# A change to a kernel

A Trainium2 kernel in Tile for eight cores. Each change is traced through the code before it is run; then its result is given, and at the end why.

## The inputs

From the reference program:

~~~python
kernel_name = 'mk_perceiver_d1_seqx_r4_bc1ea7'
~~~

The reference program's inputs, by name, type and shape, before any split over the cores:

~~~text
x: bfloat16 [32, 64, 256]
ctx_768: bfloat16 [32, 1601, 192]
L0_xattn_w_q: bfloat16 [256, 1024]
L0_xattn_w_kv: bfloat16 [192, 2048]
L0_xattn_w_out: bfloat16 [1024, 256]
L0_xattn_b_out: bfloat16 [256]
L0_attn_time_decay: bfloat16 [256]
L0_attn_time_first: bfloat16 [256]
L0_attn_time_mix_key: bfloat16 [1, 1, 256]
L0_attn_time_mix_value: bfloat16 [1, 1, 256]
L0_attn_time_mix_receptance: bfloat16 [1, 1, 256]
L0_attn_Wk: bfloat16 [256, 256]
L0_attn_Wv: bfloat16 [256, 256]
L0_attn_Wr: bfloat16 [256, 256]
L0_attn_Wo: bfloat16 [256, 256]
L0_attn_bo: bfloat16 [256]
L0_ffn_w1: bfloat16 [256, 1024]
L0_ffn_b1: bfloat16 [1024]
L0_ffn_w2: bfloat16 [1024, 256]
L0_ffn_b2: bfloat16 [256]
~~~

## The kernel

This version passes the check below.

~~~python
import concourse.bass as bass
from concourse import mybir
BF = mybir.dt.bfloat16
F32 = mybir.dt.float32
ACTF = mybir.ActivationFunctionType
ALU = mybir.AluOpType
NB = 4
NT = 1601
W = 1664
SLOTS = ([0, 1, 2, 3], [4, 5, 6], [7, 8, 9], [10, 11, 12])
EPS = 1e-5
RB = NB
L_LO = 1e-25
L_HI = 1e30
def input_shard_spec():
    ax = ("core_a", "core_b", "hbm")
    return {"x": (ax, None, None), "ctx_768": (ax, None, None)}
def kernel(tc, ins, outs):
    nc = tc.nc
    out = outs[0]
    x = ins["x"]
    ctx = ins["ctx_768"]
    w_q, w_kv, w_o = ins["L0_xattn_w_q"], ins["L0_xattn_w_kv"], ins["L0_xattn_w_out"]
    with tc.sbuf_pool(name="const", bufs=1) as cp, tc.sbuf_pool(name="work", bufs=2) as wp, \
            tc.psum_pool(name="pss", bufs=2) as pss, tc.psum_pool(name="psx", bufs=4) as psx, \
            tc.manual_schedule():
        def ct(shape, dt, name):
            return cp.tile(shape, dt, name=name)
        xt = ct([128, 2, 256], BF, "xt")
        wq = ct([128, 2, 1024], BF, "wq")
        wkT = ct([128, 8, 256], BF, "wkT")
        wv = ct([128, 2, 1024], BF, "wv")
        wo = ct([128, 8, 256], BF, "wo")
        w1 = ct([128, 2, 1024], BF, "w1")
        w2 = ct([128, 8, 256], BF, "w2")
        CT = ct([128, 3, NB, W + 16], BF, "CT")
        cn = ct([128, NB, 13, 194], BF, "cn")
        rw = ct([18, 128], BF, "rw")
        vec = ct([128, 18], F32, "vec")
        identb = ct([128, 128], BF, "identb")
        epst = ct([128, 1], F32, "epst")
        x3T = ct([128, 2, 128], BF, "x3T")
        x2T = ct([128, 2, 128], BF, "x2T")
        x2b = ct([128, 256], F32, "x2b")
        hT0 = ct([128, 8, 128], BF, "hT0")
        er = ct([128, 2, 128], F32, "er")
        sc = [ct([128, 4, 65], F32, f"sc{o}") for o in range(2)]
        nd = [ct([128, 4, 64], F32, f"nd{o}") for o in range(2)]
        q1 = [ct([128, 128], F32, f"q1{o}") for o in range(2)]
        wz = ct([128, 512], BF, "wz")
        CTs = ct([128, 3, W + 16], BF, "CTs")
        cns = ct([128, 13, 194], BF, "cns")
        qTs = ct([128, 8, 64], BF, "qTs")
        oTs = ct([128, 8, 64], BF, "oTs")
        bo1 = ct([128, 256], BF, "bo1")
        bo2 = ct([128, 256], BF, "bo2")
        bo3 = ct([128, 256], BF, "bo3")
        rT = {n: ct([128, 2, 256], BF, "rT" + n) for n in ("k", "v", "r", "o")}
        rA = {n: ct([128, 2, 256], BF, "rA" + n) for n in ("k", "v", "r")}
        rB = {n: ct([128, 2, 256], BF, "rB" + n) for n in ("k", "v", "r")}
        td = ct([128, 2], F32, "td")
        etf = ct([128, 2], F32, "etf")
        omm = ct([128, 6], F32, "omm")
        D0 = ct([128, 2, 4, 65], F32, "D0")
        D1 = ct([128, 2, 4, 65], F32, "D1")
        xnT = ct([128, 2, 2, 65], BF, "xnT")
        onb = [ct([128, 2, 256], BF, f"on{i}") for i in range(6)]
        xlT = ct([128, 2, 256], BF, "xlT")
        qT = ct([128, 8, 256], BF, "qT")
        oT = ct([128, 8, 256], BF, "oT")
        mine = [ct([128, 256], BF, "mine0"), ct([128, 256], BF, "mine1")]
        Lall = ct([128, 32], F32, "Lall")
        flg = ct([1, 1], mybir.dt.int32, "flg")
        mz = ct([128, 128], BF, "mz")
        onesT = ct([128, 2, 128], BF, "onesT")
        xf = x[:, :, :].rearrange("b q f -> (b q) f")
        wqv = w_q[:, :].rearrange("(t p) f -> p t f", p=128)
        def load_ct(b, r0, rows):
            src = bass.AP(ctx[:, :, :].tensor, (b * NT + r0) * 192, [[192, rows], [1, 384]])
            nc.sync.dma_start_transpose(out=CT[:, :, b, 16 + r0:16 + r0 + rows], in_=src)
        def load_cn(b, i0, i1, eng=None):
            (eng or nc.sync).dma_start(out=cn[:, b, i0:i1, 0:192], in_=ctx[b, i0 * 128:i1 * 128, :].rearrange("(i p) c -> p i c", p=128))
        nc.scalar.preload_act_table_set("natural_log_exp_and_others")
        nc.sync.dma_start(out=xt[:], in_=xf.rearrange("(t p) f -> p t f", p=128))
        nc.scalar.dma_start(out=wq[:, :, 0:256], in_=wqv[:, :, 0:256])
        nc.sync.dma_start_transpose(out=wkT[:, 0:2, 0:192], in_=w_kv[:, 0:256])
        load_ct(0, 0, 512)
        nc.vector.memset(CT[:, :, :, 1616:1680], 0.0)
        nc.gpsimd.memset(wz[:], 0.0)
        nc.gpsimd.memset(identb[:], 0.0)
        nc.gpsimd.affine_select(out=identb[:], in_=identb[:], compare_op=ALU.not_equal, fill=1.0, base=0,
                                pattern=[[-1, 128]], channel_multiplier=1)
        nc.gpsimd.memset(epst[:], EPS)
        load_cn(0, 0, 4, nc.gpsimd)
        load_cn(0, 4, 7, nc.gpsimd)
        nc.gpsimd.memset(cn[:, :, :, 192:194], 1.0)
        nc.gpsimd.memset(cn[64:128, :, 12, :], 0.0)
        nc.gpsimd.memset(cn[64:65, :, 12, 192:193], 1.0)
        with nc.allow_non_contiguous_dma(reason="one row of the context per batch, transposed"):
            nc.scalar.dma_start(out=CT[:, 2, :, 15:16], in_=ctx[:, 0:1, 64:192].rearrange("b o c -> c b o"))
            nc.scalar.dma_start(out=CT[64:128, 1, :, 15:16], in_=ctx[:, 0:1, 0:64].rearrange("b o c -> c b o"))
            nc.scalar.dma_start(out=wq[:, :, 256:512], in_=wqv[:, :, 256:512])
            load_ct(0, 512, 384)
            load_ct(0, 896, 384)
            nc.sync.dma_start_transpose(out=wkT[:, 2:4, 0:192], in_=w_kv[:, 256:512])
            load_ct(0, 1280, 320)
            nc.sync.dma_start(out=CT[:, 0, :, 1616:1617], in_=ctx[:, 1600:1601, 0:128].rearrange("b o c -> c b o"))
            nc.sync.dma_start(out=CT[0:64, 1, :, 1616:1617], in_=ctx[:, 1600:1601, 128:192].rearrange("b o c -> c b o"))
            load_cn(0, 7, 10)
            load_cn(0, 10, 12)
        nc.sync.dma_start(out=cn[0:64, :, 12, 0:192], in_=ctx[:, 1536:1600, :].rearrange("b p c -> p b c"))
        nc.sync.dma_start(out=cn[64:65, :, 12, 0:192], in_=ctx[:, 1600:1601, :].rearrange("b p c -> p b c"))
        def load_vecs():
            for i, (nm, n) in enumerate((("L0_ffn_b1", 8), ("L0_attn_time_decay", 2), ("L0_attn_time_first", 2),
                                         ("L0_attn_time_mix_key", 2), ("L0_attn_time_mix_value", 2),
                                         ("L0_attn_time_mix_receptance", 2))):
                r0 = (0, 8, 10, 12, 14, 16)[i]
                src = ins[nm]
                src = src[:] if len(src.shape) == 1 else src[0, 0, :]
                nc.sync.dma_start(out=rw[r0:r0 + n, :], in_=src.rearrange("(a p) -> a p", p=128))
        def load_b(b):
            load_ct(b, 0, 1600)
            load_cn(b, 0, 12)
        def load_w():
            for nm in ("k", "v", "r", "o"):
                nc.sync.dma_start_transpose(out=rT[nm][:], in_=ins["L0_attn_W" + nm][:, :])
            nc.sync.dma_start(out=wo[:], in_=w_o[:, :].rearrange("(t p) f -> p t f", p=128))
            nc.sync.dma_start(out=bo1[:], in_=ins["L0_xattn_b_out"][:].partition_broadcast(128))
            nc.sync.dma_start(out=bo2[:], in_=ins["L0_attn_bo"][:].partition_broadcast(128))
        def load_w2():
            nc.sync.dma_start(out=bo3[:], in_=ins["L0_ffn_b2"][:].partition_broadcast(128))
            nc.sync.dma_start(out=w1[:], in_=ins["L0_ffn_w1"][:, :].rearrange("(t p) f -> p t f", p=128))
            nc.sync.dma_start(out=w2[:], in_=ins["L0_ffn_w2"][:, :].rearrange("(t p) f -> p t f", p=128))
        nc.sync.dma_start_transpose(out=wkT[:, 4:8, 0:192], in_=w_kv[:, 512:1024])
        nc.sync.dma_start(out=wq[:, :, 512:1024], in_=wqv[:, :, 512:1024])
        nc.sync.dma_start(out=wv[:, 0, :], in_=w_kv[0:128, 1024:2048])
        nc.sync.dma_start(out=wv[0:64, 1, :], in_=w_kv[128:192, 1024:2048])
        load_vecs()
        load_b(1)
        def rstd(rs, mv):
            nc.scalar.activation(rs, mv[:, 1:2], ACTF.Ln, bias=epst[:])
            nc.scalar.activation(rs, rs, ACTF.Exp, scale=-0.5)
        def layernorm(dst, src):
            st = wp.tile([128, 6], F32, name="st")
            mv = wp.tile([128, 2], F32, name="mv")
            rs = wp.tile([128, 1], F32, name="rs")
            nc.vector.bn_stats(st[:], src)
            nc.vector.bn_aggr(mv[:], st[:])
            rstd(rs[:], mv)
            nc.vector.tensor_scalar(out=dst, in0=src, scalar1=mv[:, 0:1], scalar2=rs[:], op0=ALU.subtract, op1=ALU.mult)
        def bank(name="x"):
            return psx.tile([128, 512], F32, name=name, tag="x")
        def bankb():
            return psx.tile([128, 1024], BF, name="xb", tag="x")
        def ln_x0():
            xn = [wp.tile([128, 256], BF, name=f"xn0{t}", bufs=1) for t in range(2)]
            mv = [wp.tile([128, 2], F32, name=f"mv0{t}", bufs=1) for t in range(2)]
            rs = [wp.tile([128, 1], F32, name=f"rs0{t}", bufs=1) for t in range(2)]
            for t in range(2):
                st = wp.tile([128, 6], F32, name="st")
                nc.vector.bn_stats(st[:], xt[:, t, :])
                nc.vector.bn_aggr(mv[t][:], st[:])
                rstd(rs[t][:], mv[t])
            return xn, mv, rs
        def ln_norm(a, t):
            xn, mv, rs = a
            nc.vector.tensor_scalar(out=xn[t][:], in0=xt[:, t, :], scalar1=mv[t][:, 0:1], scalar2=rs[t][:],
                                    op0=ALU.subtract, op1=ALU.mult)
        def ln_t(a, t):
            ps = bankb()
            v = ps[:, 0:256].rearrange("p (f q) -> p f q", f=2)
            for f in range(2):
                nc.tensor.transpose(v[:, f], a[0][t][:, f * 128:(f + 1) * 128], identb[:])
            nc.vector.tensor_copy(xlT[:, :, t * 128:(t + 1) * 128], v)
        def q_first(t):
            cs = slice(t * 128, t * 128 + 128)
            for m in range(2):
                ps = bank()
                for f in range(2):
                    nc.tensor.matmul(ps[:, 0:128], wq[:, f, m * 128:(m + 1) * 128], xlT[:, f, cs], start=(f == 0), stop=(f == 1))
                (nc.vector.tensor_copy if m == 0 else nc.scalar.copy)(qT[:, m, cs], ps[:, 0:128])
        def q_part(k):
            ps = bank()
            v = ps[:].rearrange("p (m q) -> p m q", m=2)
            for m in range(2):
                for f in range(2):
                    nc.tensor.matmul(v[:, m], wq[:, f, (2 * k + m) * 128:(2 * k + m + 1) * 128], xlT[:, f, :],
                                     start=(f == 0), stop=(f == 1))
            nc.vector.tensor_copy(qT[:, 2 * k:2 * k + 2, :], v)
        QP = {}
        def q_abs(b, k, eng="dve"):
            qp = wp.tile([128, 3, 2, 128], BF, name="qp", bufs=3)
            QP[(b, k)] = qp
            pa, pb = bank(), bank()
            va = pa[:, 0:384].rearrange("p (j c) -> p j c", j=3)
            vb = pb[:, 0:384].rearrange("p (j c) -> p j c", j=3)
            for pi in range(2):
                pair = 2 * k + pi
                for j in range(3):
                    for (v, r) in ((va, 0), (vb, 64)):
                        nc.tensor.matmul(v[:, j, pi * 64:(pi + 1) * 64], wkT[r:r + 64, pair, j * 64:j * 64 + 128],
                                         (qTs[r:r + 64, pair, :] if b == RB else qT[r:r + 64, pair, b * 64:(b + 1) * 64]),
                                         start=True, stop=True)
            if eng == "act":
                for j in range(3):
                    nc.vector.tensor_copy(qp[:, j, 0, :], va[:, j])
                    nc.scalar.copy(qp[:, j, 1, :], vb[:, j])
            else:
                nc.vector.tensor_copy(qp[:, :, 0, :], va)
                nc.vector.tensor_copy(qp[:, :, 1, :], vb)
        SP = {}
        MR = {}
        def row_max(b, k):
            qp = QP[(b, k)]
            mr = wp.tile([128, 2, 128], BF, name="mr", bufs=1)
            for h in range(2):
                mx = wp.tile([128, 4], F32, name="mx")
                for c in range(4):
                    w = 512 if c < 3 else NT - 1536
                    ps = bank()
                    for j in range(3):
                        c0 = 16 + c * 512 - (1 if j == 1 else 0)
                        nc.tensor.matmul(ps[:, 0:w], qp[0:64, j, h, :], CTs[0:64, (0, 2, 1)[j], c0:c0 + w],
                                         start=(j == 0), stop=(j == 2))
                    nc.vector.tensor_reduce(out=mx[:, c:c + 1], in_=ps[:, 0:w], op=ALU.max, axis=mybir.AxisListType.X)
                m1 = wp.tile([128, 1], F32, name="m1")
                nc.vector.tensor_reduce(out=m1[:], in_=mx[:], op=ALU.max, axis=mybir.AxisListType.X)
                for c in (0, 64):
                    nc.vector.tensor_scalar(out=mz[:, c:c + 1], in0=m1[:], scalar1=-1.0, scalar2=None, op0=ALU.mult)
                ps = bankb()
                nc.tensor.transpose(ps[:, 0:128], mz[:], identb[:])
                nc.vector.tensor_copy(mr[:, h, :], ps[:, 0:128])
            MR[(b, k)] = mr
        def s_mm(pv, bk, off, h0, h1, t, b, k):
            r = 64 * bk
            guard = b == RB
            qp = QP[(b, k)]
            res = []
            for j in range(3):
                blk = (0, 2, 1)[j]
                c0 = 16 + t * 128 - (1 if (j == 1 or (bk == 1 and j == 2)) else 0)
                stat = CTs[r:r + 64, blk, c0:c0 + 128] if guard else CT[r:r + 64, blk, b, c0:c0 + 128]
                res.append((pv[bk][:, off:off + (h1 - h0) * 128], stat,
                            qp[r:r + 64, j, h0:h1, :], j == 0, j == 2 and not guard))
            if guard:
                res.append((pv[bk][:, off:off + (h1 - h0) * 128], onesT[r:r + 64, 1 if t == 12 else 0, :],
                            MR[(b, k)][r:r + 64, h0:h1, :], False, True))
            return res
        def emit_s(n):
            b, k, s = n // 16, (n // 4) % 4, n % 4
            ts = SLOTS[s]
            if b == RB:
                ps = (bank("psA"), bank("psB"))
                pv = [t_[:] for t_ in ps]
            else:
                ps = pss.tile([128, 2, 512], F32, name="ps", tag="s")
                pv = [ps[:, 0], ps[:, 1]]
            la = s_mm(pv, 0, 0, 0, 2, ts[0], b, k)
            lb = s_mm(pv, 1, 0, 0, 2, ts[1], b, k)
            if s == 0:
                la += s_mm(pv, 0, 256, 0, 2, ts[2], b, k)
                lb += s_mm(pv, 1, 256, 0, 2, ts[3], b, k)
                w = 512
            else:
                la += s_mm(pv, 0, 256, 0, 1, ts[2], b, k)
                lb += s_mm(pv, 1, 256, 1, 2, ts[2], b, k)
                w = 384
            for a, bb in zip(la, lb):
                for (o, l, rr, st, sp) in (a, bb):
                    nc.tensor.matmul(o, l, rr, start=st, stop=sp)
            P = wp.tile([128, 2, 512], BF, name="P", bufs=3)
            if b == RB:
                for i in range(2):
                    nc.scalar.activation(P[:, i, 0:w], pv[i][:, 0:w], ACTF.Exp, scale=0.125)
            else:
                nc.scalar.activation(P[:, :, 0:w], ps[:, :, 0:w], ACTF.Exp, scale=0.125)
            SP[n] = P
        ACC = {}
        def emit_pv(n):
            b, k, s = n // 16, (n // 4) % 4, n % 4
            ts = SLOTS[s]
            if s == 0:
                ACC[(b, k)] = (bank("accA"), bank("accB"))
            acc = ACC[(b, k)]
            P = SP.pop(n)
            if s == 0:
                units = [(ts[i], h, i % 2, (i // 2) * 256 + h * 128) for i in range(4) for h in range(2)]
            else:
                units = [(ts[i], h, i, h * 128) for i in range(2) for h in range(2)]
                units += [(ts[2], h, h, 256) for h in range(2)]
            for i, (t, h, bk, col) in enumerate(units):
                for half in range(2):
                    r = 64 * half
                    nc.tensor.matmul(acc[half][:, h * 256:h * 256 + 193], P[r:r + 64, bk, col:col + 128],
                                     (cns[r:r + 64, t, 0:193] if b == RB else cn[r:r + 64, b, t, 0:193]), start=(s == 0 and i == 0),
                                     stop=(s == 3 and i >= len(units) - 2), skip_group_check=True)
        ON = {}
        def evac(b, k):
            pa, pb = ACC.pop((b, k))
            va = pa[:].rearrange("p (h c) -> p h c", h=2)[:, :, 0:193]
            vb = pb[:].rearrange("p (h c) -> p h c", h=2)[:, :, 0:193]
            ua = wp.tile([128, 2, 193], F32, name="ua")
            u = wp.tile([128, 2, 193], F32, name="u")
            rl = wp.tile([128, 2, 1], F32, name="rl")
            on = onb[(b * 4 + k) % 6]
            nc.vector.tensor_copy(ua[:], va)
            nc.vector.tensor_tensor(out=u[:], in0=vb, in1=ua[:], op=ALU.add)
            nc.vector.reciprocal(rl[:], u[:, :, 192:193])
            nc.vector.tensor_tensor(out=on[:, :, 0:192], in0=u[:, :, 0:192], in1=rl[:].to_broadcast([128, 2, 192]), op=ALU.mult)
            i = (b * 4 + k) * 2
            if b != RB:
                nc.gpsimd.tensor_copy(Lall[:, i:i + 2].unsqueeze(2), u[:, :, 192:193])
            co = wp.tile([128, 4, 128], BF, name="co", bufs=8)
            CO[(b, k)] = co
            if b < 3 and b != RB:
                nc.sync.dma_start_transpose(out=co[:], in_=on[:].rearrange("p h c -> p (h c)"))
            else:
                ON[(b, k)] = on
        CO = {}
        def evac_last(b, k):
            pa, pb = ACC.pop((b, k))
            va = pa[:].rearrange("p (h c) -> p h c", h=2)[:, :, 0:193]
            vb = pb[:].rearrange("p (h c) -> p h c", h=2)[:, :, 0:193]
            on = onb[(b * 4 + k) % 6]
            co = [wp.tile([128, 2, 128], BF, name=f"col{h}", bufs=1) for h in range(2)]
            ua = [wp.tile([128, 193], F32, name=f"ual{h}", bufs=1) for h in range(2)]
            u = [wp.tile([128, 193], F32, name=f"ul{h}", bufs=1) for h in range(2)]
            rl = [wp.tile([128, 1], F32, name=f"rll{h}", bufs=1) for h in range(2)]
            i = (b * 4 + k) * 2
            for h in range(2):
                nc.scalar.copy(ua[h][:], va[:, h])
            for h in range(2):
                nc.vector.tensor_tensor(out=u[h][:], in0=vb[:, h], in1=ua[h][:], op=ALU.add)
            for h in range(2):
                nc.vector.reciprocal(rl[h][:], u[h][:, 192:193])
            for h in range(2):
                nc.vector.tensor_scalar(out=on[:, h, 0:192], in0=u[h][:, 0:192], scalar1=rl[h][:], scalar2=None, op0=ALU.mult)
                nc.gpsimd.tensor_copy(Lall[:, i + h:i + h + 1], u[h][:, 192:193])
            ON[(b, k)] = (on, co)
        def t_last(b, k):
            on, co = ON.pop((b, k))
            for h in range(2):
                ps = bankb()
                for cc in range(2):
                    nc.tensor.transpose(ps[:, cc * 128:(cc + 1) * 128], on[:, h, cc * 128:(cc + 1) * 128], identb[:])
                (nc.scalar.copy if h else nc.vector.tensor_copy)(co[h][:], ps[:, 0:256].rearrange("p (i q) -> p i q", i=2))
            CO[(b, k)] = co
        def t_part(b, k):
            on = ON.pop((b, k))
            co = CO[(b, k)]
            ps = bankb()
            for h in range(2):
                for cc in range(2):
                    i = h * 2 + cc
                    nc.tensor.transpose(ps[:, i * 128:(i + 1) * 128], on[:, h, cc * 128:(cc + 1) * 128], identb[:])
            nc.vector.tensor_copy(co[:], ps[:, 0:512].rearrange("p (i q) -> p i q", i=4))
        def v_part(b, k0, k1):
            ps = bank()
            for k in range(k0, k1):
                co = CO.pop((b, k))
                for pi in range(2):
                    pair = 2 * k + pi
                    o = (pair - 2 * k0) * 64
                    for cc in range(2):
                        for h in range(2):
                            nc.tensor.matmul(ps[64 * h:64 * h + 64, o:o + 64], wv[:, cc, pair * 128 + h * 64:pair * 128 + h * 64 + 64],
                                             (co[h][:, cc, pi * 64:(pi + 1) * 64] if isinstance(co, list) else
                                              co[:, h * 2 + cc, pi * 64:(pi + 1) * 64]), start=(cc == 0), stop=(cc == 1))
            n = 2 * (k1 - k0)
            dst = oTs[:, 2 * k0:2 * k1, :] if b == RB else oT[:, 2 * k0:2 * k1, b * 64:(b + 1) * 64]
            nc.vector.tensor_copy(dst, ps[:, 0:64 * n].rearrange("p (m q) -> p m q", m=n))
        def transpose_x(dst, src):
            ps = bankb()
            v = ps[:, 0:256].rearrange("p (f q) -> p f q", f=2)
            for f in range(2):
                nc.tensor.transpose(v[:, f, :], src[:, f * 128:(f + 1) * 128], identb[:])
            nc.vector.tensor_copy(dst, v.rearrange("p f (b q) -> p f b q", b=2) if len(dst.shape) == 4 else v)
        def ln_stats(src):
            st = wp.tile([128, 6], F32, name="st")
            mv = wp.tile([128, 2], F32, name="mv")
            rs = wp.tile([128, 1], F32, name="rs")
            nc.vector.bn_stats(st[:], src)
            nc.vector.bn_aggr(mv[:], st[:])
            return mv, rs
        def tail0():
            xb = wp.tile([128, 256], F32, name="xb", bufs=1)
            nc.gpsimd.tensor_tensor(out=xb[:], in0=xt[:, 0, :], in1=bo1[:], op=ALU.add)
            ps = bank()
            for m in range(8):
                nc.tensor.matmul(ps[:, 0:256], oT[:, m, 0:128], wo[:, m, :], start=(m == 0), stop=(m == 7))
            x1 = wp.tile([128, 256], F32, name="x1", bufs=1)
            nc.vector.tensor_tensor(out=x1[:], in0=ps[:, 0:256], in1=xb[:], op=ALU.add)
            mv, rs = ln_stats(x1[:])
            yield 41
            rstd(rs[:], mv)
            x1b = wp.tile([128, 256], F32, name="x1b", bufs=1)
            nc.gpsimd.tensor_tensor(out=x1b[:], in0=x1[:], in1=bo2[:], op=ALU.add)
            yield 42
            xn = wp.tile([128, 256], BF, name="xn")
            nc.vector.tensor_scalar(out=xn[:], in0=x1[:], scalar1=mv[:, 0:1], scalar2=rs[:], op0=ALU.subtract, op1=ALU.mult)
            yield 44
            transpose_x(xnT[:, :, :, 1:65], xn)
            xd = wp.tile([128, 2, 2, 64], F32, name="xd", bufs=1)
            xm = {nm: wp.tile([128, 2, 2, 64], BF, name="xm" + nm, bufs=1) for nm in ("k", "v", "r")}
            nc.gpsimd.tensor_tensor(out=xd[:], in0=xnT[:, :, :, 1:65], in1=xnT[:, :, :, 0:64], op=ALU.subtract)
            for i, nm in enumerate(("k", "v", "r")):
                xs = wp.tile([128, 2, 2, 64], F32, name="xsm", bufs=1)
                mix = vec[:, 12 + 2 * i:14 + 2 * i].unsqueeze(2).unsqueeze(3).to_broadcast([128, 2, 2, 64])
                nc.gpsimd.tensor_tensor(out=xs[:], in0=xd[:], in1=mix, op=ALU.mult)
                nc.gpsimd.tensor_tensor(out=xm[nm][:], in0=xs[:], in1=xnT[:, :, :, 0:64], op=ALU.add)
            yield 48
            kvb, rb = bank(), bank()
            def proj(nm, ps):
                v = ps.rearrange("p (o b q) -> p o b q", o=2, b=2)
                for o in range(2):
                    for f in range(2):
                        nc.tensor.matmul(v[:, o], rT[nm][:, f, o * 128:(o + 1) * 128], xm[nm][:, f], start=(f == 0), stop=(f == 1))
                return v
            kv = proj("k", kvb[:, 0:256])
            vv = proj("v", kvb[:, 256:512])
            rv = proj("r", rb[:, 0:256])
            for o in range(2):
                nc.scalar.activation(D1[:, o, 2:4, 1:65], kv[:, o], ACTF.Exp)
            er = wp.tile([128, 2, 128], F32, name="er0", bufs=1)
            nc.scalar.activation(er[:], rv.rearrange("p o b q -> p o (b q)"), ACTF.Exp, scale=-1.0)
            for o in range(2):
                nc.vector.tensor_tensor(out=D1[:, o, 0:2, 1:65], in0=vv[:, o], in1=D1[:, o, 2:4, 1:65], op=ALU.mult)
            yield 50
            sc = wp.tile([128, 2, 4, 65], F32, name="sc", bufs=1)
            nc.vector.tensor_tensor_scan(out=sc[:].rearrange("p o g t -> p (o g t)"), data0=D0[:].rearrange("p o g t -> p (o g t)"),
                                         data1=D1[:].rearrange("p o g t -> p (o g t)"), initial=0.0, op0=ALU.mult, op1=ALU.add)
            yield 52
            nd = wp.tile([128, 2, 4, 64], F32, name="nd", bufs=1)
            for o in range(2):
                nc.vector.scalar_tensor_tensor(out=nd[:, o], in0=D1[:, o, :, 1:65], scalar=etf[:, o:o + 1],
                                               in1=sc[:, o, :, 0:64], op0=ALU.mult, op1=ALU.add)
            q1 = wp.tile([128, 2, 128], F32, name="q1", bufs=1)
            num = nd[:, :, 0:2, :].rearrange("p o b q -> p o (b q)")
            den = nd[:, :, 2:4, :].rearrange("p o b q -> p o (b q)")
            nc.vector.scalar_tensor_tensor(out=q1[:], in0=er[:], scalar=1.0, in1=den, op0=ALU.add, op1=ALU.mult)
            yield 53
            nc.scalar.activation(q1[:], q1[:], ACTF.Ln)
            nc.scalar.activation(q1[:], q1[:], ACTF.Exp, scale=-1.0)
            yield 54
            g = wp.tile([128, 2, 128], BF, name="g", bufs=1)
            nc.vector.tensor_tensor(out=g[:], in0=num, in1=q1[:], op=ALU.mult)
            yield 56
            ps = bank()
            for o in range(2):
                nc.tensor.matmul(ps[:, 0:256], g[:, o, :], rT["o"][:, o, :], start=(o == 0), stop=(o == 1))
            x2 = wp.tile([128, 256], F32, name="x2", bufs=1)
            nc.vector.tensor_tensor(out=x2[:], in0=ps[:, 0:256], in1=x1b[:], op=ALU.add)
            mv, rs = ln_stats(x2[:])
            yield 57
            rstd(rs[:], mv)
            nc.gpsimd.tensor_tensor(out=x2b[:], in0=x2[:], in1=bo3[:], op=ALU.add)
            yield 58
            xn = wp.tile([128, 256], BF, name="xn")
            nc.vector.tensor_scalar(out=xn[:], in0=x2[:], scalar1=mv[:, 0:1], scalar2=rs[:], op0=ALU.subtract, op1=ALU.mult)
            yield 60
            transpose_x(x2T[:], xn)
            yield 99
        def ffn0_up(main, ms=range(8), upv=None):
            if main and upv is None:
                up = pss.tile([128, 2, 512], F32, name="up", tag="s")
                upv = [up[:, 0], up[:, 1]]
            elif upv is None:
                upv = [bank()[:], bank()[:]]
            for m in ms:
                for f in range(2):
                    nc.tensor.matmul(upv[m // 4][:, (m % 4) * 128:(m % 4 + 1) * 128], w1[:, f, m * 128:(m + 1) * 128], x2T[:, f, :],
                                     start=(f == 0), stop=(f == 1))
            return upv
        def ffn0_relu(upv):
            for m in (6, 7):
                nc.vector.tensor_scalar(out=hT0[:, m, :], in0=upv[m // 4][:, (m % 4) * 128:(m % 4 + 1) * 128], scalar1=vec[:, m:m + 1],
                                        scalar2=0.0, op0=ALU.add, op1=ALU.max)
            for m in range(6):
                nc.scalar.activation(hT0[:, m, :], upv[m // 4][:, (m % 4) * 128:(m % 4 + 1) * 128], ACTF.Relu, bias=vec[:, m:m + 1])
        def ffn0_down():
            ps = bank()
            for m in range(8):
                nc.tensor.matmul(ps[:, 0:256], hT0[:, m, :], w2[:, m, :], start=(m == 0), stop=(m == 7))
            return ps
        def ffn0_out(ps):
            nc.vector.tensor_tensor(out=mine[0][:], in0=ps[:, 0:256], in1=x2b[:], op=ALU.add)
        R = {}
        def layernorm2(dst, src):
            st = wp.tile([128, 6], F32, name="st")
            mv = wp.tile([128, 2], F32, name="mv")
            rs = wp.tile([128, 1], F32, name="rs")
            xc = [wp.tile([128, 128], F32, name=f"xc{i}", bufs=1) for i in range(2)]
            nc.vector.bn_stats(st[:], src)
            nc.vector.bn_aggr(mv[:], st[:])
            rstd(rs[:], mv)
            for i in (1, 0):
                nc.vector.tensor_scalar(out=xc[i][:], in0=src[:, i * 128:(i + 1) * 128], scalar1=mv[:, 0:1], scalar2=None, op0=ALU.subtract)
            nc.vector.tensor_scalar(out=dst[0][:], in0=xc[0][:], scalar1=rs[:], scalar2=None, op0=ALU.mult)
            nc.scalar.mul(dst[1][:], xc[1][:], rs[:])
        def transpose_x2(dst, src):
            ps = bankb()
            v = ps[:, 0:256].rearrange("p (f q) -> p f q", f=2)
            for f in range(2):
                nc.tensor.transpose(v[:, f, :], src[f][:], identb[:])
            nc.vector.tensor_copy(dst, v.rearrange("p f (b q) -> p f b q", b=2) if len(dst.shape) == 4 else v)
        def warm(n):
            w = bank("warm")
            for _ in range(n):
                nc.tensor.matmul(w[:], wz[:, 0:128], wz[:], start=True, stop=True)
        def tail1_head(ms, first):
            r = R["res"][:, 0, 0:256]
            if first:
                nc.tensor.matmul(r, identb[:], xt[:, 1, :], start=True, stop=False, skip_group_check=True)
                nc.tensor.matmul(r, identb[:], bo1[:], start=False, stop=False, skip_group_check=True)
            for m in ms:
                nc.tensor.matmul(r, oT[:, m, 128:256], wo[:, m, :], start=False, stop=(m == 7), skip_group_check=True)
        def tail1_a(main):
            r = R["res"][:, 0, 0:256]
            xn = [wp.tile([128, 128], BF, name=f"xs{i}") for i in range(2)]
            layernorm2(xn, r)
            f0 = ffn0_down()
            transpose_x2(xnT[:, :, :, 1:65], xn)
            nc.tensor.matmul(r, identb[:], bo2[:], start=False, stop=False, skip_group_check=True)
            if main:
                R["good"] = nc.values_load(flg[0:1, 0:1], min_val=0, max_val=128)
            def proj(nm, dst, os=(0, 1)):
                for o in os:
                    v = dst[:, o * 128:(o + 1) * 128].rearrange("p (b q) -> p b q", b=2)
                    i = 0
                    for f in range(2):
                        for (w, sh) in ((rA[nm], 1), (rB[nm], 0)):
                            nc.tensor.matmul(v, w[:, f, o * 128:(o + 1) * 128], xnT[:, f, :, sh:sh + 64], start=(i == 0), stop=(i == 3))
                            i += 1
            ffn0_out(f0)
            for o in range(2):
                kb = bank()
                proj("k", kb, (o,))
                nc.scalar.activation(D1[:, o, 2:4, 1:65], kb[:, o * 128:(o + 1) * 128].rearrange("p (b q) -> p b q", b=2), ACTF.Exp)
            vb = bank()
            proj("v", vb)
            proj("r", R["res"][:, 1])
            res = R["res"]
            nc.scalar.activation(er[:], res[:, 1, 0:256].rearrange("p (o q) -> p o q", o=2), ACTF.Exp, scale=-1.0)
            for o in range(2):
                nc.vector.tensor_tensor(out=D1[:, o, 0:2, 1:65], in0=vb[:, o * 128:(o + 1) * 128].rearrange("p (b q) -> p b q", b=2),
                                        in1=D1[:, o, 2:4, 1:65], op=ALU.mult)
            for o in range(2):
                nc.vector.tensor_tensor_scan(out=sc[o][:].rearrange("p g t -> p (g t)"), data0=D0[:, o].rearrange("p g t -> p (g t)"),
                                             data1=D1[:, o].rearrange("p g t -> p (g t)"), initial=0.0, op0=ALU.mult, op1=ALU.add)
            for gr in (slice(2, 4), slice(0, 2)):
                for o in range(2):
                    nc.vector.scalar_tensor_tensor(out=nd[o][:, gr], in0=D1[:, o, gr, 1:65], scalar=etf[:, o:o + 1],
                                                   in1=sc[o][:, gr, 0:64], op0=ALU.mult, op1=ALU.add)
                if gr.start == 2:
                    for o in range(2):
                        nc.vector.scalar_tensor_tensor(out=q1[o][:], in0=er[:, o, :], scalar=1.0,
                                                       in1=nd[o][:, 2:4, :].rearrange("p b q -> p (b q)"), op0=ALU.add, op1=ALU.mult)
                        nc.scalar.activation(q1[o][:], q1[o][:], ACTF.Ln)
                        nc.scalar.activation(q1[o][:], q1[o][:], ACTF.Exp, scale=-1.0)
        def tail1_b():
            r = R["res"][:, 0, 0:256]
            g = [wp.tile([128, 128], BF, name=f"g{o}", bufs=1) for o in range(2)]
            for o in range(2):
                nc.vector.tensor_tensor(out=g[o][:], in0=nd[o][:, 0:2, :].rearrange("p b q -> p (b q)"), in1=q1[o][:], op=ALU.mult)
            for o in range(2):
                nc.tensor.matmul(r, g[o][:], rT["o"][:, o, :], start=False, stop=(o == 1), skip_group_check=True)
            xn = [wp.tile([128, 128], BF, name=f"xs{i}") for i in range(2)]
            layernorm2(xn, r)
            warm(5)
            transpose_x2(x3T[:], xn)
            nc.tensor.matmul(r, identb[:], bo3[:], start=False, stop=False, skip_group_check=True)
            hT = [wp.tile([128, 128], BF, name=f"h{m}", bufs=1) for m in range(8)]
            for m in range(8):
                ps = bank()
                for f in range(2):
                    nc.tensor.matmul(ps[:, 0:128], w1[:, f, m * 128:(m + 1) * 128], x3T[:, f, :], start=(f == 0), stop=(f == 1))
                if m % 2:
                    nc.scalar.activation(hT[m][:], ps[:, 0:128], ACTF.Relu, bias=vec[:, m:m + 1])
                else:
                    nc.vector.tensor_scalar(out=hT[m][:], in0=ps[:, 0:128], scalar1=vec[:, m:m + 1], scalar2=0.0,
                                            op0=ALU.add, op1=ALU.max)
            for m in range(8):
                nc.tensor.matmul(r, hT[m][:], w2[:, m, :], start=False, stop=(m == 7), skip_group_check=True)
            nc.vector.tensor_copy(mine[1][:], r)
        def params_a():
            ps = bankb()
            nc.tensor.transpose(ps[:, 0:18], rw[:], identb[0:18, 0:18])
            nc.vector.tensor_copy(vec[:], ps[:, 0:18])
            nc.scalar.activation(td[:], vec[:, 8:10], ACTF.Exp)
            nc.scalar.activation(td[:], td[:], ACTF.Exp, scale=-1.0)
            nc.scalar.activation(etf[:], vec[:, 10:12], ACTF.Exp)
            nc.vector.tensor_scalar(out=omm[:], in0=vec[:, 12:18], scalar1=-1.0, scalar2=1.0, op0=ALU.mult, op1=ALU.add)
            for o in range(2):
                nc.gpsimd.tensor_scalar(out=D0[:, o, :, 1:65], in0=D0[:, o, :, 1:65], scalar1=td[:, o:o + 1],
                                        scalar2=None, op0=ALU.add)
            for i, nm in enumerate(("k", "v", "r")):
                for f in range(2):
                    nc.gpsimd.tensor_scalar(out=rA[nm][:, f, :], in0=rT[nm][:, f, :], scalar1=vec[:, 12 + 2 * i + f:13 + 2 * i + f],
                                            scalar2=None, op0=ALU.mult)
                    nc.gpsimd.tensor_scalar(out=rB[nm][:, f, :], in0=rT[nm][:, f, :], scalar1=omm[:, 2 * i + f:2 * i + f + 1],
                                            scalar2=None, op0=ALU.mult)
        okb = ct([128, 1], BF, "okb")
        def flag_dve():
            ok = wp.tile([128, 32], F32, name="ok", bufs=1)
            nc.vector.tensor_scalar(out=ok[:], in0=Lall[:], scalar1=L_HI, scalar2=None, op0=ALU.is_le)
            nc.vector.scalar_tensor_tensor(out=ok[:], in0=Lall[:], scalar=L_LO, in1=ok[:], op0=ALU.is_ge, op1=ALU.mult)
            nc.vector.tensor_reduce(out=okb[:], in_=ok[:], op=ALU.min, axis=mybir.AxisListType.X)
        def flag_pe():
            ps = bank()
            nc.tensor.matmul(ps[0:1, 0:1], okb[:], cn[:, 0, 0, 192:193], start=True, stop=True)
            nc.scalar.copy(flg[:], ps[0:1, 0:1])
        def redo():
            with tc.For_i(0, NB, 1) as i:
                src = CT[:].rearrange("p j b w -> p j (b w)")
                nc.vector.tensor_copy(CTs[:, :, 16:], src[:, :, bass.ds(i * (W + 16) + 16, W)])
                nc.vector.tensor_copy(CTs[:, 2, 15:16], src[:, 2, bass.ds(i * (W + 16) + 15, 1)])
                nc.vector.tensor_copy(CTs[64:128, 1, 15:16], src[64:128, 1, bass.ds(i * (W + 16) + 15, 1)])
                nc.vector.tensor_copy(cns[:], cn[:].rearrange("p b t c -> p (b t) c")[:, bass.ds(i * 13, 13), :])
                nc.vector.tensor_copy(qTs[:], qT[:, :, bass.ds(i * 64, 64)])
                for k in range(4):
                    q_abs(RB, k)
                    row_max(RB, k)
                    for s_ in range(4):
                        emit_s(RB * 16 + k * 4 + s_)
                        emit_pv(RB * 16 + k * 4 + s_)
                    evac(RB, k)
                    t_part(RB, k)
                    v_part(RB, k, k + 1)
                nc.vector.tensor_copy(oT[:, :, bass.ds(i * 64, 64)], oTs[:])
            for _ in tail0():
                pass
            tail1_head(range(8), True)
            ffn0_relu(ffn0_up(False))
            tail1_a(False)
        aux = {}
        def at(n, f, *a):
            aux.setdefault(n, []).append((f, a))
        def wk_wrap(p0, p1):
            nc.vector.tensor_copy(wkT[:, p0:p1, 192:256], wkT[:, p0:p1, 0:64])
        at(2, wk_wrap, 2, 4)
        at(5, wk_wrap, 4, 8)
        for b in range(NB):
            for k in range(4):
                n = b * 16 + k * 4
                if n > 0:
                    at(n - (2 if n == 4 else 3), q_abs, b, k)
            if b < 3:
                at((22, 38, 50)[b], v_part, b, 0, 4)
        at(0, lambda: ln_t(lx, 1))
        at(2, q_first, 1)
        for k in range(1, 4):
            at((0, 1, 4, 8)[k], q_part, k)
        at(3, load_w)
        at(12, load_w2)
        at(8, load_b, 2)
        at(24, load_b, 3)
        at(14, params_a)
        for k in range(3):
            at(48 + 4 * k + 6, t_part, 3, k)
        at(63, v_part, 3, 0, 3)
        g1 = tail0()
        g1 = [tail0(), 40]
        def g1_step(n):
            if n == g1[1]:
                g1[1] = next(g1[0])
        for n in range(40, 64):
            at(n, g1_step, n)
        warm(8)
        lx = ln_x0()
        ln_norm(lx, 0)
        ln_t(lx, 0)
        warm(1)
        nc.vector.tensor_copy(wkT[:, 0:2, 192:256], wkT[:, 0:2, 0:64])
        q_first(0)
        q_abs(0, 0, "act")
        warm(1)
        ln_norm(lx, 1)
        nc.gpsimd.memset(wv[64:128, 1, :], 0.0)
        for t in onb:
            nc.gpsimd.memset(t[:, :, 192:256], 0.0)
        nc.gpsimd.memset(mz[:], 0.0)
        nc.gpsimd.memset(onesT[:, 0, :], 1.0)
        nc.gpsimd.memset(onesT[:, 1, 0:65], 1.0)
        nc.gpsimd.memset(onesT[:, 1, 65:128], 0.0)
        nc.gpsimd.memset(D0[:], 0.0)
        nc.gpsimd.memset(D1[:], 0.0)
        nc.gpsimd.memset(xnT[:], 0.0)
        emit_s(0)
        for n in range(64):
            if n + 1 < 64:
                emit_s(n + 1)
            for f, a in aux.get(n, ()):
                f(*a)
            emit_pv(n)
            if n == 63:
                evac_last(3, 3)
            elif n % 4 == 3:
                evac(n // 16, (n // 4) % 4)
        R["res"] = pss.tile([128, 2, 512], F32, name="res", tag="s")
        tail1_head(range(6), True)
        up = ffn0_up(True, range(4))
        t_last(3, 3)
        ffn0_up(True, range(4, 8), up)
        flag_dve()
        v_part(3, 3, 4)
        ffn0_relu(up)
        tail1_head((6, 7), False)
        flag_pe()
        tail1_a(True)
        with tc.If(R["good"] != 128):
            redo()
        ev = [ct([128, 8, 256], BF, "ev0"), ct([128, 8, 256], BF, "ev1")]
        of = out[:, :, :].rearrange("(r b) q f -> (b q) r f", r=8)
        with tc.collective(replica_groups=[list(range(8))], shared_outs=[e[:] for e in ev], sems=2) as cc:
            n0 = cc.remote_dma_broadcast_einops(ev[0][:], mine[0][:], remote_sem=cc.sems[0], repeat="R p f -> S p R f")
            tail1_b()
            n1 = cc.remote_dma_broadcast_einops(ev[1][:], mine[1][:], remote_sem=cc.sems[1], repeat="R p f -> S p R f")
            cc.wait_inc(cc.sems[0], n0, acquire=[ev[0][:]])
            nc.sync.dma_start(out=of[0:128], in_=ev[0][:])
            cc.wait_inc(cc.sems[1], n1, acquire=[ev[1][:]])
        nc.sync.dma_start(out=of[128:256], in_=ev[1][:])
~~~

## The check

Each version is built for the chip and then run in the instruction-level simulator with its race detector on. The run must end, and the outputs must be finite and agree with the reference within bounds. A version can fail by a data race, a semaphore race, a deadlock, NaN or inf, wrong values, a read of memory that it has not written, or a refusal by the build. The simulator fills memory that was never written with NaN and refuses most reads of bytes that still belong to an earlier tile. Tile gives a tile its slot at its first write; tiles of one tag take their slots in the order in which the code first writes them, while other ready work may be reordered; a deadlock over slots is found when the kernel is built. The race detector takes semaphore waits and drains, with what follows from them, as order. Queue order serves between TensorE's matmuls and transposes, except in the row-tile case below; on another engine it does not order a compute instruction's write after an earlier compute instruction's read, whatever the distance. It also counts as data races, when nothing orders them, two engines on one PSUM bank and 32-partition quadrant, reads included; two matmuls from different row tiles of one tiling mode into one bank and quadrant; and two Pool instructions in which different Q7 cores both read or both write the same 16 partitions, the cores being counted from each operand's start partition. A wait on an engine's compute instruction covers its earlier compute instructions. Most reads of SBUF or PSUM bytes last written under another tensor's name are refused, padding included.

## Change 1, to the kernel above

~~~diff
--- before.py
+++ after.py
@@ -91,8 +91,6 @@
         nc.gpsimd.affine_select(out=identb[:], in_=identb[:], compare_op=ALU.not_equal, fill=1.0, base=0,
                                 pattern=[[-1, 128]], channel_multiplier=1)
         nc.gpsimd.memset(epst[:], EPS)
-        load_cn(0, 0, 4, nc.gpsimd)
-        load_cn(0, 4, 7, nc.gpsimd)
         nc.gpsimd.memset(cn[:, :, :, 192:194], 1.0)
         nc.gpsimd.memset(cn[64:128, :, 12, :], 0.0)
         nc.gpsimd.memset(cn[64:65, :, 12, 192:193], 1.0)
@@ -102,8 +100,8 @@
             nc.scalar.dma_start(out=wq[:, :, 256:512], in_=wqv[:, :, 256:512])
             load_ct(0, 512, 384)
             load_ct(0, 896, 384)
+            load_ct(0, 1280, 320)
             nc.sync.dma_start_transpose(out=wkT[:, 2:4, 0:192], in_=w_kv[:, 256:512])
-            load_ct(0, 1280, 320)
             nc.sync.dma_start(out=CT[:, 0, :, 1616:1617], in_=ctx[:, 1600:1601, 0:128].rearrange("b o c -> c b o"))
             nc.sync.dma_start(out=CT[0:64, 1, :, 1616:1617], in_=ctx[:, 1600:1601, 128:192].rearrange("b o c -> c b o"))
             load_cn(0, 7, 10)
@@ -518,6 +516,8 @@
             r = R["res"][:, 0, 0:256]
             xn = [wp.tile([128, 128], BF, name=f"xs{i}") for i in range(2)]
             layernorm2(xn, r)
+            if main:
+                warm(1)
             f0 = ffn0_down()
             transpose_x2(xnT[:, :, :, 1:65], xn)
             nc.tensor.matmul(r, identb[:], bo2[:], start=False, stop=False, skip_group_check=True)
@@ -532,27 +532,26 @@
                             nc.tensor.matmul(v, w[:, f, o * 128:(o + 1) * 128], xnT[:, f, :, sh:sh + 64], start=(i == 0), stop=(i == 3))
                             i += 1
             ffn0_out(f0)
-            for o in range(2):
+            for o in (1, 0):
                 kb = bank()
                 proj("k", kb, (o,))
                 nc.scalar.activation(D1[:, o, 2:4, 1:65], kb[:, o * 128:(o + 1) * 128].rearrange("p (b q) -> p b q", b=2), ACTF.Exp)
-            vb = bank()
-            proj("v", vb)
-            proj("r", R["res"][:, 1])
+            for o in (1, 0):
+                vb = bank()
+                proj("v", vb, (o,))
+                nc.vector.tensor_tensor(out=D1[:, o, 0:2, 1:65], in0=vb[:, o * 128:(o + 1) * 128].rearrange("p (b q) -> p b q", b=2),
+                                        in1=D1[:, o, 2:4, 1:65], op=ALU.mult)
+                (nc.gpsimd if o else nc.vector).tensor_tensor_scan(
+                    out=sc[o][:].rearrange("p g t -> p (g t)"), data0=D0[:, o].rearrange("p g t -> p (g t)"),
+                    data1=D1[:, o].rearrange("p g t -> p (g t)"), initial=0.0, op0=ALU.mult, op1=ALU.add)
             res = R["res"]
+            proj("r", res[:, 1])
             nc.scalar.activation(er[:], res[:, 1, 0:256].rearrange("p (o q) -> p o q", o=2), ACTF.Exp, scale=-1.0)
             for o in range(2):
-                nc.vector.tensor_tensor(out=D1[:, o, 0:2, 1:65], in0=vb[:, o * 128:(o + 1) * 128].rearrange("p (b q) -> p b q", b=2),
-                                        in1=D1[:, o, 2:4, 1:65], op=ALU.mult)
-            for o in range(2):
-                nc.vector.tensor_tensor_scan(out=sc[o][:].rearrange("p g t -> p (g t)"), data0=D0[:, o].rearrange("p g t -> p (g t)"),
-                                             data1=D1[:, o].rearrange("p g t -> p (g t)"), initial=0.0, op0=ALU.mult, op1=ALU.add)
-            for gr in (slice(2, 4), slice(0, 2)):
-                for o in range(2):
+                for gr in (slice(2, 4), slice(0, 2)):
                     nc.vector.scalar_tensor_tensor(out=nd[o][:, gr], in0=D1[:, o, gr, 1:65], scalar=etf[:, o:o + 1],
                                                    in1=sc[o][:, gr, 0:64], op0=ALU.mult, op1=ALU.add)
-                if gr.start == 2:
-                    for o in range(2):
+                    if gr.start == 2:
                         nc.vector.scalar_tensor_tensor(out=q1[o][:], in0=er[:, o, :], scalar=1.0,
                                                        in1=nd[o][:, 2:4, :].rearrange("p b q -> p (b q)"), op0=ALU.add, op1=ALU.mult)
                         nc.scalar.activation(q1[o][:], q1[o][:], ACTF.Ln)
@@ -570,8 +569,9 @@
             transpose_x2(x3T[:], xn)
             nc.tensor.matmul(r, identb[:], bo3[:], start=False, stop=False, skip_group_check=True)
             hT = [wp.tile([128, 128], BF, name=f"h{m}", bufs=1) for m in range(8)]
+            ex = pss.tile([128, 2, 512], F32, name="ex", tag="s")
             for m in range(8):
-                ps = bank()
+                ps = ex[:, m - 4] if m in (4, 5) else bank()
                 for f in range(2):
                     nc.tensor.matmul(ps[:, 0:128], w1[:, f, m * 128:(m + 1) * 128], x3T[:, f, :], start=(f == 0), stop=(f == 1))
                 if m % 2:
@@ -683,6 +683,8 @@
         nc.gpsimd.memset(onesT[:, 1, 0:65], 1.0)
         nc.gpsimd.memset(onesT[:, 1, 65:128], 0.0)
         nc.gpsimd.memset(D0[:], 0.0)
+        load_cn(0, 0, 4, nc.gpsimd)
+        load_cn(0, 4, 7, nc.gpsimd)
         nc.gpsimd.memset(D1[:], 0.0)
         nc.gpsimd.memset(xnT[:], 0.0)
         emit_s(0)
~~~

### Trace

**Step 1, the hunks.**
1. The two Pool loads `load_cn(0, 0, 4, nc.gpsimd)` and `load_cn(0, 4, 7, nc.gpsimd)` leave the head of the Pool stream. They write `cn[:, 0, 0:7, 0:192]`.
2. `load_ct(0, 1280, 320)` goes ahead of the `wkT[:, 2:4, 0:192]` transpose. Both are on the sync queue.
3. `warm(1)` enters `tail1_a` when `main`: one more `psx` tile, tag "x", never read.
4. The k loop runs `(1, 0)`. v is projected per half into its own `bank()`. The scan for `o == 1` moves to Pool. `proj("r", ...)` comes last. The nd/q1 loops are exchanged.
5. `ex`, a new `pss` tile of tag "s" (two banks), serves m = 4 and 5 in `tail1_b`.
6. The two loads reappear after `nc.gpsimd.memset(D0[:], 0.0)`.

**Step 2, hunks 1 and 6.** Could a reader of `cn` now be issued before its data? Batch 0 tiles 0..3 are first read in `emit_pv(0)` and tiles 4..6 in `emit_pv(1)`, through `cn[r:r + 64, b, t, 0:193]`. Both are emitted in the 64-trip loop, after `emit_s(0)`, which itself follows the new place of the loads. Nothing between the old and the new place reads `cn`. `redo` and `flag_pe` come much later. The writer therefore still precedes the reader in program order, and Tile draws the DMA-to-PE wait.

Do the memsets now collide with the loads? `cn[:, :, :, 192:194]` covers columns 192 and 193, and the loads cover 0..191. `cn[64:128, :, 12, :]` is tile 12, and the loads cover tiles 0..6. The bytes are disjoint, so the reversed order changes no value. The memsets overlap among themselves exactly as they stand in both versions, with the loads outside their run of three, so the change takes no wait away from between them.

**Step 3, hunk 2.** `load_ct(0, 1280, 320)` writes `CT` columns 1296..1615. The vector memset writes 1616..1679, and the single-column loads on sync write 1616. Neither overlaps it. `wkT[:, 2:4]` is read by `wk_wrap(2, 4)` at n = 2 and by `q_abs(0, 1)` at n = 2, both emitted later. Two transposes on one queue are one descriptor stream; for a pair of transposes, the Trainium skill's DMA page warns only of those on different streams. The swap costs only time.

**Step 4, hunk 3.** Can the extra tile close a cycle over the four "x" slots? Tiles in write order around it: two from `t_last`, one from `v_part`, one from `flag_pe`, then `warm`, `f0`, the transpose tile, kb(1), kb(0), vb(1), vb(0). `warm` needs at most the first `t_last` tile freed, which a copy on vector does. `f0` needs at most the second, a scalar copy. The transpose tile needs at most the `v_part` copy, and kb(1) at most the `flg` copy. kb(0) follows `warm`, whose last access is its own matmul. vb(1) needs at most `f0` freed by `ffn0_out`, emitted on vector before the k loop. vb(0) needs at most the `xnT` copy. Each releaser is emitted before the tile that waits, so no cycle arises. `wz` was zeroed at the top and nothing rewrites it.

**Step 5, hunk 4, PSUM.** kb(1) uses columns 128..255 of its bank and kb(0) columns 0..127 of another. The activation and the multiply read the same `o*128` slice as the projection writes. Each group is four matmuls, `start` at i == 0 and `stop` at i == 3, so no stale bit is added on. For r, both halves go into `res[:, 1]`. Half 1's start clears that bank's bits after half 0 has finished. The residual group sits in `res[:, 0]`, another bank, and is not cleared. `res = R["res"]` now precedes its use in `proj("r", res[:, 1])`.

**Step 6, hunk 4, values.** Does each scan have its full input? For o = 1: ACT writes `D1[:, 1, 2:4, 1:65]`, vector writes `D1[:, 1, 0:2, 1:65]`, then the scan reads `D1[:, 1]` and `D0[:, 1]`. Column 0 of every 65-wide group is zero in both, from the memsets; `params_a` adds only to `1:65`. The recurrence thus restarts at each group. The o = 0 trip is the same on vector. Later, per o, nd 2:4 is written, q1 is formed from it and `er`, then nd 0:2 is written. `er` has its activation above the loop. `tail1_b` reads `nd[o][:, 0:2]` and `q1[o]`, all written. The arithmetic is the same as before with the halves reordered.

**Step 7, the Pool scan.** Is the operand set legal? `sc[1]`, `D0[:, 1]` and `D1[:, 1]` are SBUF fp32 tiles made by `ct`, each flattened to [128, 260]. No PSUM operand appears, so the PSUM page's bar on GpSimd is not met. All start at partition 0, as do the earlier Pool accesses to `D0` and `D1`, so a core meets only its own 16 partitions there. Whether Pool accepts this opcode remains: the skill names `tensor_tensor_scan` only in its VectorE text and gives no list that excludes Pool. The printed code uses Pool for `tensor_tensor`, `tensor_scalar` and `affine_select`, which does not settle it. This stays open as a risk of H.

Ordering: Pool waits for vector's and ACT's writes of `D1`, and vector's nd for o = 1 waits for Pool's `sc[1]`; these are tracked tile accesses. In `redo`, `tail0` and the second `tail1_a` rewrite `D1` after Pool's read, and the second `tail1_a` rewrites `sc[1]` after vector's read; again cross-engine pairs that Tile tracks. Vector's scan of `D0[:, 0]` shares only reads with Pool.

**Step 8, hunk 5.** Tag "s" has two slots of two banks. `res` holds one until `nc.vector.tensor_copy(mine[1][:], r)`. `up` holds the other, last read in `ffn0_relu(up)` before `tail1_a`. `ex` is first written at m = 4 of `tail1_b`, so it takes the slot of `up`, freed long before. `redo` takes no "s" tile: its `emit_s` uses `bank`, and `ffn0_up(False)` uses `bank()`. No wait on `res` is needed, so no deadlock.

Indices: m = 4 gives `ex[:, 0]`, m = 5 gives `ex[:, 1]`, then `[:, 0:128]`, as `upv` is sliced. m = 4 is evacuated by vector and m = 5 by ACT, from different banks. PE may write bank 1 while vector reads bank 0, which is no collision. m = 0..3, 6, 7 take six "x" tiles; m = 6 waits at most for evacuations already emitted. Space is unchanged, 4 + 4 banks.

**Step 9, weighing.** Loads, slots, banks and scan inputs all close. The riskiest new access is the Pool scan writing `sc[1]`; its data is closed by `in1=sc[o][:, gr, 0:64]`, a tracked read after a tracked write, and its operands are SBUF only. The one fault that remains possible is a refusal of the scan on Pool, which no printed line establishes. The forecast is a pass, with H as the alternative.

Verdict before the run: it passes the check (chance of passing: 69 in 100).

### Result

The version was refused by the build.

~~~text
ValueError: I-2967: Engine Pool is invalid for TensorScalarPtr instruction. Must be DVE. A tensor_tensor_scan runs only on the Vector engine (DVE), and the compiler refuses the program. Use nc.vector.tensor_tensor_scan
~~~

## Trying a fix

Step 7 of the trace already left this open: it asked whether Pool accepts the opcode. The message answers it: I-2967 names Engine Pool as invalid and says a tensor_tensor_scan runs only on the Vector engine. The line at fault is `(nc.gpsimd if o else nc.vector).tensor_tensor_scan(`; both halves need `nc.vector`.

~~~diff
--- before.py
+++ after.py
@@ -542,5 +542,5 @@
                 nc.vector.tensor_tensor(out=D1[:, o, 0:2, 1:65], in0=vb[:, o * 128:(o + 1) * 128].rearrange("p (b q) -> p b q", b=2),
                                         in1=D1[:, o, 2:4, 1:65], op=ALU.mult)
-                (nc.gpsimd if o else nc.vector).tensor_tensor_scan(
+                nc.vector.tensor_tensor_scan(
                     out=sc[o][:].rearrange("p g t -> p (g t)"), data0=D0[:, o].rearrange("p g t -> p (g t)"),
                     data1=D1[:, o].rearrange("p g t -> p (g t)"), initial=0.0, op0=ALU.mult, op1=ALU.add)
~~~

With both scans on the Vector engine no Pool scan is left, and the other scan, in `tail0`, was there already. Each scan follows the multiply that fills `D1[:, o, 0:2, 1:65]`, and its semaphore waits are tracked. No tile, bank or slot is added. What remains is a fault that the build refusal hid, in the moved loads, in the extra `warm(1)` tile or in `ex` in the slot of `up`; steps 2, 4 and 8 found none. Chance of passing: 85 in 100.

The patched version passed the check.

The pass confirms that the scan's engine was what the build refused. It also shows that nothing the refusal hid fails the check with these edits together, though the patched version was not run on a chip. The patch cures the fault. It gives up the change's overlap of a Pool scan for `o == 1` with Vector work. No other scan is on Pool, so no other place needs mending.

## Why change 1 failed

What decides the case is the instruction's engine: `tensor_tensor_scan` is an instruction of the Vector engine alone. That rule comes from the message, and the operands' memory, dtype and order play no part in it. Before the change both scans, in `tail0` and `tail1_a`, were written as `nc.vector.tensor_tensor_scan`, so the question of another engine did not arise.

On a chip. The build refuses this version, so no program exists and nothing reaches a chip.

The trace in hindsight. Step 7 asked the right question, and the weighing went wrong. It left the opcode open as "a risk of H", and step 9 then forecast a pass on the ground that "no printed line establishes" a refusal. An operand check (SBUF, fp32, partition 0) was allowed to stand in for an opcode check.

The printed code pointed the other way. Both scans of the passing kernel are on `nc.vector`, while its Pool arithmetic is `tensor_tensor`, `tensor_scalar` and `tensor_copy`. The Trainium skill's VectorE page also names `tensor_tensor_scan` among the instructions whose start partitions the compiler back end compares. None of this states the rule, but together it should have lowered the chance given to a pass.

Steps 2, 3, 4, 5, 6 and 8, on loads, slots, banks and scan inputs, agree with the pass of the patched version, which keeps those edits.

To carry over. When a change moves an instruction to another engine, check that this engine has the opcode before checking operands and order; a `tensor_tensor_scan` belongs on the Vector engine only.
